# A change to a kernel

A Trainium2 kernel in raw Bass. Each change is traced through the code before it is run; then its result is given, and at the end why.

## The inputs

The reference program's inputs, by name, type and shape:

~~~text
L0_attn_x: float32 [1, 8192, 512]
L0_attn_wq: float32 [512, 512]
L0_attn_bq: float32 [512]
L0_attn_wk: float32 [512, 512]
L0_attn_bk: float32 [512]
L0_attn_wv: float32 [512, 512]
L0_attn_bv: float32 [512]
L0_attn_wbeta: float32 [512, 16]
L0_attn_bbeta: float32 [16]
L0_attn_wo: float32 [512, 512]
L0_attn_bo: float32 [512]
L0_attn_w1: float32 [512, 2048]
L0_attn_b1: float32 [2048]
L0_attn_w2: float32 [2048, 512]
L0_attn_b2: float32 [512]
L0_attn_ln1_scale: float32 [512]
L0_attn_ln2_scale: float32 [512]
L0_ffn_Win: float32 [512, 64]
L0_ffn_bin_: float32 [64]
L0_ffn_W1: float32 [64, 16]
L0_ffn_b1: float32 [64, 16]
L0_ffn_W2: float32 [64, 16]
L0_ffn_b2: float32 [64]
L0_ffn_Wout: float32 [64, 512]
L0_ffn_bout: float32 [512]
~~~

## The kernel

This version passes the check below. Parts that the changes do not touch are left out, as marked.

~~~python
from contextlib import ExitStack
import concourse.bass as bass
import concourse.mybir as mybir
import numpy as np
F32 = mybir.dt.float32
F32R = mybir.dt.float32r
ALU = mybir.AluOpType
ACT = mybir.ActivationFunctionType
AX = mybir.AxisListType
P = 128
D = 512
NF = D // P
HEADS, HD = 16, 32
GROUPS = HEADS // 4
DFF = 2048
NM = DFF // P
TOK = 512
NB = TOK // P
SUP = 1024
CH = 32
NC = SUP // CH
NU = GROUPS * NC
TC = TOK // CH
TU = GROUPS * TC
K2, V2, Q2, P2, B2 = range(5)
# ... lines 26 to 32 stand in the diff
    j = (p % CH)[:, None]
# ... lines 34 to 42 stand in the diff
PROJ = [("b", 0)] + [(k, g4) for g4 in range(GROUPS) for k in ("v", "q", "k")]
PROJ_AT = {kg: j for j, kg in enumerate(PROJ)}
# ... lines 45 to 48 left out
def solver_slots(systems):
    slots = [[] for _ in range(2 * NC * systems)]
    turn = 1200
    for s in range(1, systems):
        steps = [("turn", n, turn) for n in range(GROUPS)]
        for j in range(1, CH - 1):
            w = 3 * (CH - 1 - j) * j + 64
            steps += [("mul", j, w), ("add", j, w)]
        steps += [("back", n, turn) for n in range(GROUPS)]
        begin, end = max(0, 2 * (NC * (s - 1) - 8)), 2 * (NC * s - 8)
        share = sum(w for _, _, w in steps) / (end - begin - 1)
        credit, at = 0, 0
        for half in range(begin, end):
# ... lines 62 to 71 stand in the diff
    NBLK = T // P
    x_v = a["L0_attn_x"].rearrange("a (t b p) d -> (a t) p b d", b=NB, p=P)
    out_v = out.rearrange("a (t b p) d -> (a t) p b d", b=NB, p=P)
    x1_v = x1_d.rearrange("(t b p) d -> t p b d", b=NB, p=P)
    z_v = z_d.rearrange("(t b p) d -> t p b d", b=NB, p=P)
# ... lines 77 to 87 left out
    def heads(b):
        return b.rearrange("p h j -> p (h j)")
    with ExitStack() as top:
        def sems(names):
            return [top.enter_context(nc.semaphore(n)) for n in names.split()]
        def sbuf(stack, name, shape, dt=F32):
            return stack.enter_context(nc.sbuf_tensor(name, shape, dt))
        bank = [top.enter_context(nc.psum_tensor(f"bank{i}", [P, 512], F32)) for i in range(8)]
        cst = sbuf(top, "cst", [P, C_END])
        win = sbuf(top, "win", [P, NF, P])
        wout = sbuf(top, "wout", [P, D])
        w1t = sbuf(top, "w1t", [P, 8])
        b1t = sbuf(top, "b1t", [P, 8])
        w2t = sbuf(top, "w2t", [P, 8])
        bint = sbuf(top, "bint", [P, 1])
        b2t = sbuf(top, "b2t", [P, 1])
        boutb = sbuf(top, "boutb", [P, D])
# ... lines 105 to 113 stand in the diff
        d_x, d_x1, (p_win, p_wout) = sems("d_x0 d_x1"), sems("d_s0 d_s1"), sems("p_win p_wout")
        d_stage = sems(" ".join(f"d_stage{i}" for i in range(8)))
        STAGED2 = 32
        STAGED3 = [48] * 4 + [16] * 4
        with ExitStack() as st:
            kb2 = [sbuf(st, f"kb{i}", [P, TC, GROUPS, CH]) for i in range(2)]
            vb = sbuf(st, "vb", [P, TC, GROUPS, CH])
            qk = sbuf(st, "qk", [P, 2, TC, GROUPS, CH])
            pb = sbuf(st, "pb", [P, TC, GROUPS, CH])
            rawk = sbuf(st, "rawk", [P, TC, GROUPS, CH])
            kbuf = sbuf(st, "kbuf", [P, TC, GROUPS, CH])
            ltb = sbuf(st, "ltb", [P, TC, GROUPS, CH])
            sq = sbuf(st, "sq", [P, TC, CH])
# ... lines 127 to 133 stand in the diff
            wbeta = rawk[:, 0:4, :, :].rearrange("p k g c -> p k (g c)")
            wp["b"] = sbuf(st, "wb_hi", [P, NF, P], F32R), sbuf(st, "wb_lo", [P, NF, P], F32R)
# ... lines 136 to 158 stand in the diff
        v_bn0, v_ag0, v_nm0, v_xb, v_g, v_x1, v_bn1, v_ag1, v_nm1, v_ri, v_h, v_lo = sems(
            "v_bn0 v_ag0 v_nm0 v_xb v_g v_x1 v_bn1 v_ag1 v_nm1 v_ri v_h v_lo")
        v_bs, v_V, v_K, v_nrm, v_rn, v_kn, v_KT, v_kbT, v_lt, v_P, v_wbc, v_wb, v_wlo = sems(
            "v_bs v_V v_K v_nrm v_rn v_kn v_KT v_kbT v_lt v_P v_wbc v_wb v_wlo")
        o_z, o_rs0, o_rs1, o_ri, o_bg, o_pow, o_kb = sems("o_z o_rs0 o_rs1 o_ri o_bg o_pow o_kb")
        def product(e, o, lhs, rhs, first, last):
# ... lines 165 to 167 left out
        def sp_project(e):
# ... lines 169 to 181 left out
            def store_v(t):
                e.wait_ge(v_V, 4 * t + 4)
                e.dma_start(slot(t, V2), chunked(vb[:, :, :, :])).then_inc(d_v, 16)
# ... lines 185 to 187 left out
            def store_k(t):
                e.wait_ge(v_kn, 4 * t + 4)
                e.dma_start(slot(t, K2), chunked(kb2[t % 2][:, :, :, :])).then_inc(d_k, 16)
# ... lines 191 to 193 left out
            def store_gram(t):
                e.wait_ge(v_lt, 16 * t + 16)
                e.dma_start(lt_d[t // 2, :, (t % 2) * TC:(t % 2 + 1) * TC, :, :], ltb[:, :, :, :]).then_inc(d_lts, 16)
                e.wait_ge(v_P, 16 * t + 16)
                e.dma_start(slot(t, P2), chunked(pb[:, :, :, :])).then_inc(d_p, 16)
            def load_weights(i):
                j = i % 8
# ... lines 201 to 206 stand in the diff
            e.dma_start(wbraw[:, :, :], a["L0_attn_wbeta"].rearrange("(k p) h -> p k h", p=P)).then_inc(d_w1, 16)
            for h in range(4):
                e.dma_start(bbeta[32 * h:32 * h + GROUPS, :],
# ... lines 210 to 217 left out
            for i in range(8, 12):
                load_weights(i)
# ... lines 220 to 230 stand in the diff
                store_q(t)
            store_k(NT - 1)
            store_b(NT - 1)
            store_gram(NT - 1)
        def pe_project(e):
# ... lines 236 to 255 left out
            def hidden(t):
                e.wait_ge(a_xT, 4 * t + 4)
                bank_free(WIN_BANK)
                for f in range(NF):
                    m = e.matmul(bank[WIN_BANK][:, :], win[:, f, :], xT1[:, f, :], start=f == 0, stop=f == NF - 1)
                m.then_inc(p_win, 1)
                released[WIN_BANK] = a_relu, 8 * t + 8
            def ffn_out(t):
                e.wait_ge(v_g, 8 * t + 8)
# ... lines 265 to 271 stand in the diff
                kind, g4 = PROJ[j]
                bk, c = (13 * t + j) % 3, slice(g4 * P, (g4 + 1) * P)
# ... lines 274 to 276 left out
                elif t == 0 and g4 == 0:
# ... lines 278 to 337 left out
        def act_project(e):
# ... lines 339 to 351 left out
                             scale=rs_x1[:, NB * t + b:NB * t + b + 1]).then_inc(a_y1, 1)
            def x_turned(t, f):
# ... lines 354 to 359 stand in the diff
                if f == 0:
                    if t:
# ... lines 362 to 364 left out
                e.activation(hT1[0][:, f, :], bank[H_BANK[f]][:, :], ACT.Copy,
                             scale=ln1[:, f:f + 1]).then_inc(a_hi, 1)
            def relus(t, *hs):
                for h in hs:
                    if h == 0:
                        e.wait_ge(p_win, t + 1)
# ... lines 371 to 418 left out
            def split(i):
                e.wait_ge(d_stage[i % 8], 16 * (i // 8 + 1))
                e.activation(pieces1[i][1], stage1[i % 8], ACT.Copy).then_inc(a_whi, 1)
# ... lines 422 to 511 left out
        def dve_project(e):
# ... lines 513 to 522 left out
            def shift0(t):
                e.wait_ge(o_rs0, 2 * t + 2)
                e.scalar_tensor_tensor(nm1[:, :], mv1[0][:, :, 0], -1.0, rs1[:, :],
                                       ALU.mult, ALU.mult).then_inc(v_nm0, 1)
            def add_bout(t, b):
                i = t % 2
                e.wait_ge(a_y0, 4 * t + b + 1)
                if t == 0 and b == 0:
# ... lines 531 to 547 stand in the diff
                    e.wait_ge(p_wout, 4 * t + b + 1)
                    e.wait_ge(v_xb, 4 * t + b + 1)
                    e.tensor_tensor(X[t % 2][:, b, :], bank[6 + b % 2][:, :], X[t % 2][:, b, :],
                                    ALU.add).then_inc(v_x1, 1)
# ... lines 552 to 561 left out
            def shift1(t):
                u = slice(NB * t, NB * t + NB)
                e.wait_ge(o_rs1, 2 * t + 2)
                e.scalar_tensor_tensor(nm_x1[:, u], mv1[1][:, :, 0], -1.0, rs_x1[:, u],
                                       ALU.mult, ALU.mult).then_inc(v_nm1, 1)
                e.tensor_tensor(ri[:, :], rs_x1[:, u], rs_x1[:, u], ALU.mult).then_inc(v_ri, 1)
                e.wait_ge(v_ri, 3 * t + 1)
                e.tensor_tensor(ri[:, :], ri[:, :], mv1[1][:, :, 1], ALU.mult).then_inc(v_ri, 1)
                e.wait_ge(v_ri, 3 * t + 2)
                e.tensor_scalar(ri[:, :], ri[:, :], RMS_EPS, None, ALU.add).then_inc(v_ri, 1)
            def scale_h(t, b):
# ... lines 573 to 575 left out
                e.tensor_scalar(Y[t % 2][:, b, :], Y[t % 2][:, b, :], ri[:, b:b + 1], None,
                                ALU.mult).then_inc(v_h, 1)
            def h_low(t, f):
                e.wait_ge(a_hi, 4 * t + f + 1)
                e.scalar_tensor_tensor(hT1[1][:, f, :], bank[H_BANK[f]][:, :], ln1[:, f:f + 1], hT1[0][:, f, :],
                                       ALU.mult, ALU.subtract).then_inc(v_lo, 1)
            def turn_beta(t):
# ... lines 583 to 585 left out
                e.transpose(flat(bs[:, :, :]), proj[(13 * t) % 2][:, :]).then_inc(v_bs, 1)
            def turn_v(t, g4):
# ... lines 588 to 591 left out
                e.transpose(vb[:, :, g4, :], blocks(proj[n % 2][:, :])).then_inc(v_V, 1)
# ... lines 593 to 598 left out
            def norms(t, g4):
                e.wait_ge(a_sq, 4 * t + g4 + 1)
                e.tensor_reduce(nrm[:, g4 * TC:(g4 + 1) * TC], sq[:, :, :], AX.X, ALU.add).then_inc(v_nrm, 1)
            def scale_k(t, g4):
                u, n = slice(g4 * TC, (g4 + 1) * TC), 4 * t + g4
                K = kb2[t % 2][:, :, g4, :]
# ... lines 605 to 613 stand in the diff
                e.transpose(qk[:, 1, :, g4, :], K).then_inc(v_KT, 1)
            def turn_kb(t, g4):
                e.wait_ge(o_kb, 4 * t + g4 + 1)
                e.transpose(rawk[:, :, g4, :], kbuf[:, :, g4, :]).then_inc(v_kbT, 1)
            def mask(t, n):
                g4, c = n // 4, slice(4 * (n % 4), 4 * (n % 4) + 4)
                gb = bank[6 + n % 2][:, 0:4 * WIDE].rearrange("p (u s i) -> p u s i", s=2, i=CH)
                e.wait_ge(p_gram, 16 * t + n + 1)
                if t:
                    e.wait_ge(d_lts, 16 * t)
                    e.wait_ge(d_p, 16 * t)
                e.tensor_tensor(ltb[:, c, g4, :], gb[:, :, 1, :], gmask[:, 0:1, :].broadcast_to([P, 4, CH]),
# ... lines 626 to 631 stand in the diff
            e.wait_ge(d_par, PAR)
            e.scalar_tensor_tensor(b1t[:, :], w1t[:, :], bint[:, 0:1], b1t[:, :],
                                   ALU.mult, ALU.add).then_inc(v_fold, 1)
# ... lines 635 to 642 left out
            for h in range(4):
                e.tensor_copy(wbeta[:, :, 32 * h:32 * h + GROUPS], wbraw[:, :, h:HEADS:4]).then_inc(v_wbc, 1)
            e.wait_ge(a_wb, 1)
            e.tensor_tensor(wp["b"][1][:, :, :], wbeta, wp["b"][0][:, :, :], ALU.subtract).then_inc(v_wb, 1)
# ... lines 647 to 682 left out
            for t in range(NT):
# ... lines 684 to 704 left out
                if t + 2 < NT:
                    shift0(t + 2)
# ... lines 707 to 712 stand in the diff
                    mask(t - 1, 5)
                turn_v(t, 1)
# ... lines 715 to 781 left out
        def pool_project(e):
# ... lines 783 to 789 left out
            def deviation1(t):
                u = slice(NB * t, NB * t + NB)
                e.wait_ge(v_ag1, t + 1)
                e.tensor_scalar(rs_x1[:, u], mv1[1][:, :, 1], LN_EPS, None, ALU.add).then_inc(o_rs1, 1)
# ... lines 794 to 798 left out
            def betas(t):
# ... lines 800 to 802 left out
                e.tensor_copy(bg1[t % 2][:, :, :], bs[:, :, 0:GROUPS]).then_inc(o_bg, 1)
            def root(t, g4):
                e.wait_ge(v_nrm, 4 * t + g4 + 1)
                u = slice(g4 * TC, (g4 + 1) * TC)
                e.tensor_tensor(nrm[:, u], nrm[:, u], pos_half.broadcast_to([P, TC]), ALU.pow).then_inc(o_pow, 1)
            def beta_k(t, g4):
                e.wait_ge(v_kn, 4 * t + g4 + 1)
# ... lines 810 to 812 left out
                    e.wait_ge(v_kbT, 4 * (t - 1) + g4 + 1)
                else:
# ... lines 815 to 820 stand in the diff
            deviation0(0)
            deviation1(0)
            inverse(0)
            deviation0(1)
            for t in range(NT):
                betas(t)
# ... lines 827 to 836 stand in the diff
                    deviation1(t + 1)
                root(t, 1)
# ... lines 839 to 845 stand in the diff
        with ExitStack() as st:
            wo = sbuf(st, "wo_hi", [P, NF, D], F32R), sbuf(st, "wo_lo", [P, NF, D], F32R)
            bo = sbuf(st, "bo", [P, D])
            ringA = sbuf(st, "ringA", [P, 4, 3, P])
            ringB = sbuf(st, "ringB", [P, 4, 3, P])
            lt = sbuf(st, "lt", [P, NC, GROUPS, CH])
            xt = [sbuf(st, f"xt{i}", [P, NC, GROUPS, CH]) for i in range(2)]
            sysf = sbuf(st, "sysf", [P, GROUPS, CH * (CH + 1)])
            tmp = sbuf(st, "tmp", [P, GROUPS, 16 * 15])
            nR = [sbuf(st, f"nR{i}", [P, GROUPS, CH]) for i in range(2)]
            de = [sbuf(st, f"de{i}", [P, GROUPS, HD]) for i in range(2)]
            sT = [sbuf(st, f"sT{i}", [P, GROUPS, HD]) for i in range(2)]
            oh = sbuf(st, "oT_hi", [P, GROUPS, P], F32R), sbuf(st, "oT_lo", [P, GROUPS, P], F32R)
            x1b = [sbuf(st, f"x1b{i}", [P, D]) for i in range(2)]
            zb = [sbuf(st, f"zb{i}", [P, D]) for i in range(2)]
        stage2 = [b[:, :] for b in x1b + zb]
        RK, RV, RX = range(3)
        RQ, RP, RB = range(3)
        sysb = sysf[:, :, 0:CH * CH].rearrange("p n (i j) -> p n i j", i=CH)
        diagonal = sysf[:, :, :].rearrange("p n (i x) -> p n i x", x=CH + 1)[:, :, :, 0]
        SLOTS = solver_slots(NS)
        SOLVES = 2 * (CH - 2)
        B_WO, B_R, B_DELTA, B_STATE, B_OUT = 0, (1, 3), (4, 5), 6, (7, 2)
        d_bo, d_lt = sems("d_bo d_lt")
# ... lines 870 to 878 stand in the diff
        def pair_bank(q):
# ... lines 880 to 896 stand in the diff
                e.dma_start(ringB[:, c % 4, :, :], heads_d[c, :, Q2:B2 + 1, :]).then_inc(d_B[c % 4], 16)
            def load_x1(blk):
                i = blk % 2
# ... lines 900 to 931 stand in the diff
                    load_x1(blk + 1)
# ... lines 933 to 943 stand in the diff
            def tiles(out, lhsT, rhs, first):
                for n in range(GROUPS):
                    for h in range(4):
                        r = slice(32 * h, 32 * h + 32)
                        m = e.matmul(out[r, n, :], lhsT[r, n, :], rhs[r, n, :], start=first and n == 0, stop=True,
                                     skip_group_check=True)
                return m
            def split(b):
                return b.rearrange("p (n d) -> p n d", n=GROUPS)
            def place(j):
# ... lines 954 to 956 left out
            def values(j):
                tiles(place(j), split(ringA[:, j, RX, :]), split(ringA[:, j, RV, :]), j % 2 == 0)
            def keys(j):
                tiles(split(bank[B_R[j % 2]][:, 0:P]), split(ringA[:, j, RK, :]), split(ringA[:, j, RX, :]),
                      True).then_inc(p_R, 1)
            def ahead(j):
                values(j)
                keys(j)
            def delta(j):
# ... lines 966 to 973 stand in the diff
                for k in ks:
                    f, (x, y) = k // 3, ((0, 0), (0, 1), (1, 0))[k % 3]
                    m = e.matmul(bank[B_WO][:, :], oh[x][:, f, :], wo[y][:, f, :], start=k == 0, stop=k == 11)
# ... lines 977 to 1019 stand in the diff
                        e.reg_add(now, now, 1)
                        delta(j)
                        if j == 0:
                            e.wait_ge(d_B[0], slot_b)
                            e.wait_ge(v_olo, out)
                            e.reg_add(out, out, 4)
                        out_state(j)
                        if j == 0:
                            e.wait_ge(d_A[2], slot_a)
                            e.wait_ge(d_A[3], slot_a)
# ... lines 1030 to 1035 left out
                        elif j == 3:
                            e.wait_ge(d_A[0], next_a)
                            e.wait_ge(d_A[1], next_a)
                            e.reg_add(next_a, next_a, 32)
                            ahead(0)
                        e.wait_ge(a_delta, now)
                        if j < 3:
                            e.wait_ge(d_B[j + 1], slot_b)
# ... lines 1044 to 1050 left out
                        elif j == 1:
                            e.wait_ge(v_olo, out)
                            e.wait_ge(v_z, out)
                            e.reg_add(out, out, 4)
                            out_product(range(0, 4))
                        elif j == 2:
# ... lines 1057 to 1098 stand in the diff
                             ACT.Copy).then_inc(a_delta, 2)
            def state(c):
                e.wait_ge(p_state, c + 1)
# ... lines 1102 to 1109 stand in the diff
                e.wait_ge(d_x1b[i], 16 * (blk // 2 + 1))
                if blk >= 2:
# ... lines 1112 to 1132 stand in the diff
            normalize(NBLK - 1)
        def dve_delta(e):
            def turn(s, n):
                if n == 0:
                    e.wait_ge(d_lt, 16 * (s + 1))
                if s:
                    e.wait_ge(v_back, 4 * (s - 1) + n + 1)
                e.transpose(sysb[:, n, :, :], lt[:, :, n, :].rearrange("p c i -> p i c")).then_inc(v_turn, 1)
            def back(s, n):
                e.wait_ge(v_sol, SOLVES * (s + 1))
                if n == 0:
# ... lines 1144 to 1151 stand in the diff
                tt = tmp[:, 0:3, 0:rows * j].rearrange("p n (i k) -> p n i k", i=rows)
                if kind == "mul":
                    if j == 1:
                        e.wait_ge(v_turn, 4 * s + 4)
                    else:
                        e.wait_ge(v_sol, n)
                    e.tensor_tensor(tt, N[:, :, j + 1:CH, j:j + 1].broadcast_to([P, 3, rows, j]),
                                    N[:, :, j:j + 1, 0:j].broadcast_to([P, 3, rows, j]), ALU.mult).then_inc(v_sol, 1)
                else:
                    e.wait_ge(v_sol, n + 1)
                    e.tensor_tensor(N[:, :, j + 1:CH, 0:j], N[:, :, j + 1:CH, 0:j], tt, ALU.add).then_inc(v_sol, 1)
            def solver(c, half):
                for s, kind, j in SLOTS[2 * c + half]:
                    if kind == "turn":
                        turn(s, j)
                    elif kind == "back":
                        back(s, j)
                    else:
                        solve(s, kind, j)
            def low(q):
                e.wait_ge(a_ohi, q + 1)
# ... lines 1173 to 1193 stand in the diff
                    low(2 * blk - 1)
                if at == 3:
# ... lines 1196 to 1202 left out
        def pool_delta(e):
            def solve(s, kind, j):
                rows, n = CH - 1 - j, (SOLVES + 1) * s + 2 * j - 1
                N = sysb[:, 3, :, :]
                tt = tmp[:, 3, 0:rows * j].rearrange("p (i k) -> p i k", i=rows)
                if kind == "mul":
                    if j == 1:
                        e.wait_ge(v_turn, 4 * s + 4)
                        e.memset(diagonal, 1.0).then_inc(o_sol, 1)
                    else:
                        e.wait_ge(o_sol, n)
                    e.tensor_tensor(tt, N[:, j + 1:CH, j:j + 1].broadcast_to([P, rows, j]),
                                    N[:, j:j + 1, 0:j].broadcast_to([P, rows, j]), ALU.mult).then_inc(o_sol, 1)
                else:
                    e.wait_ge(o_sol, n + 1)
                    e.tensor_tensor(N[:, j + 1:CH, 0:j], N[:, j + 1:CH, 0:j], tt, ALU.add).then_inc(o_sol, 1)
# ... lines 1219 to 1222 left out
            def add_bo(blk):
                i = blk % 2
                e.wait_ge(a_y2, blk + 1)
                if blk == 0:
                    e.wait_ge(d_bo, 16)
# ... lines 1228 to 1236 stand in the diff
                    add_bo(blk - 1)
                solver(c, 0)
                solver(c, 1)
            add_bo(NBLK - 1)
# ... lines 1241 to 1397 left out
        def act_dense(e):
# ... lines 1399 to 1449 left out
            def split(i):
                e.wait_ge(d_stage[i % 8], STAGED3[i % 8] + 16 * (i // 8 + 1))
                e.activation(pieces3[i][1], stage3[i % 8], ACT.Copy).then_inc(a_whi3, 1)
# ... lines 1453 to 1489 left out
        def dve_dense(e):
# ... lines 1491 to 1541 left out
            def split(i):
                e.wait_ge(a_whi3, i + 1)
                e.tensor_tensor(pieces3[i][2], stage3[i % 8], pieces3[i][1], ALU.subtract).then_inc(v_wlo3, 1)
# ... lines 1545 to 1586 left out
        def pool_dense(e):
# ... lines 1588 to 1590 left out
            def add_x1(t, b):
# ... lines 1592 to 1599 left out
                e.tensor_tensor(z[:, b, :], z[:, b, :], b2b[:, :], ALU.add).then_inc(o_sb, 1)
            def deviation(t):
# ... lines 1602 to 1604 left out
                e.tensor_scalar(rs3[:, :], mv3[:, :, 1], LN_EPS, None, ALU.add).then_inc(o_rs3, 1)
                e.wait_ge(o_rs3, 2 * t + 1)
                e.tensor_tensor(rs3[:, :], rs3[:, :], neg_half, ALU.pow).then_inc(o_rs3, 1)
            def add_bout(t, b):
                e.wait_ge(a_y3, 4 * t + b + 1)
                e.tensor_tensor(Z[t % 2][:, b, :], Z[t % 2][:, b, :], boutb[:, :], ALU.add).then_inc(o_xb3, 1)
# ... lines 1611 to 1624 left out
        block = top.enter_context(nc.Block())
        @block.sync
# ... lines 1627 to 1632 stand in the diff
                e.wait_ge(s, 16 * (NT // 2))
            e.drain().then_inc(done1, 1)
            sp_delta(e)
            e.wait_ge(done2, 4)
            for s in d_z:
                e.wait_ge(s, 16 * (NBLK // 2))
# ... lines 1639 to 1641 left out
        def _(e):
            act_project(e)
            e.drain().then_inc(done1, 1)
# ... lines 1645 to 1648 left out
        def _(e):
            dve_project(e)
            e.drain().then_inc(done1, 1)
# ... lines 1652 to 1655 left out
        def _(e):
            pool_project(e)
            e.drain().then_inc(done1, 1)
# ... lines 1659 to 1662 left out
        def _(e):
            pe_project(e)
            e.drain().then_inc(done1, 1)
# ... lines 1666 to 1672 left out
def kernel(**inputs):
# ... lines 1674 to 1679 left out
    arrays, args = {}, {}
    for name in _INS:
        v = _np.ascontiguousarray(inputs[name])
        arrays[f"in_{name}"] = v
        args[name] = nc.dram_tensor(f"in_{name}", v.shape, _mybir.dt.from_np(v.dtype), kind="ExternalInput").ap()
    arrays["consts"] = shape_constants()
    consts = nc.dram_tensor("consts", arrays["consts"].shape, f32, kind="ExternalInput").ap()
    shape = inputs['L0_attn_x'].shape
    T = shape[1]
    out = nc.dram_tensor("out", shape, f32, kind="ExternalOutput").ap()
    x1_d = nc.dram_tensor("x1_scratch", (T, D), f32).ap()
# ... lines 1691 to 1696 stand in the diff
~~~

## The check

Each version is built for the chip and then run in the instruction-level simulator with its race detector on. The run must end, and the outputs must be finite and agree with the reference within bounds. A version can fail by a data race, a semaphore race, a deadlock, NaN or inf, wrong values, a read of memory that it has not written, or a refusal by the build. The simulator fills memory that was never written with NaN and refuses most reads of bytes that still belong to an earlier tile. The race detector takes semaphore waits and drains, with what follows from them, as order. Queue order serves between TensorE's matmuls and transposes, except in the row-tile case below; on another engine it does not order a compute instruction's write after an earlier compute instruction's read, whatever the distance. It also counts as data races, when nothing orders them, two engines on one PSUM bank and 32-partition quadrant, reads included; two matmuls from different row tiles of one tiling mode into one bank and quadrant; and two Pool instructions in which different Q7 cores both read or both write the same 16 partitions, the cores being counted from each operand's start partition. A wait on an engine's compute instruction covers its earlier compute instructions. Most reads of SBUF or PSUM bytes last written under another tensor's name are refused, padding included.

## Change 1, to the kernel above

~~~diff
--- before.py
+++ after.py
@@ -26,7 +26,7 @@
 WIDE = 2 * CH
 LN_EPS, RMS_EPS, NORM_EPS = 1e-5, 1e-6, 1e-6
 SHORT = {"allow_slow_non_contiguous": True}
-C_ID, C_GM, C_BD, C_EYE, C_POW, C_END = 0, 128, 192, 196, 228, 244
+C_ID, C_GM, C_POW, C_END = 0, 128, 192, 204
 def shape_constants():
     c = np.zeros((P, C_END), np.float32)
     p = np.arange(P)
@@ -34,9 +34,7 @@
     i = np.arange(CH)[None, :]
     c[:, C_ID:C_GM] = np.eye(P)
     c[:, C_GM:C_GM + 32] = -1.0 * (j < i)
-    c[:, C_GM + 32:C_BD] = j <= i
-    c[:, C_BD:C_EYE] = (p // 32)[:, None] == np.arange(4)
-    c[:, C_EYE:C_POW] = j == i
+    c[:, C_GM + 32:C_POW] = j <= i
     c[:, C_POW:C_POW + 8] = -0.5
     c[:, C_POW + 8:C_END] = 0.5
     return c
@@ -62,10 +60,10 @@
             credit += share
             while at < len(steps) and (credit > 0 or half == end - 1):
                 credit -= steps[at][2]
-                slots[half].append((s, *steps[at][:2]))
+                slots[half].append((s - 1, *steps[at][:2]))
                 at += 1
     return slots
-def macaron(nc, a, consts, out, x1_d, z_d, heads_d, lt_d):
+def macaron(nc, a, consts, out, x1_d, z_d, heads_d, lt_d, xt_d):
     T = a["L0_attn_x"].shape[1]
     NT, NS = T // TOK, T // SUP
     CHUNKS = NS * NC
@@ -105,9 +103,7 @@
         rs_x1 = sbuf(top, "rs_x1", [P, NBLK])
         nm_x1 = sbuf(top, "nm_x1", [P, NBLK])
         ident = cst[:, C_ID:C_GM]
-        gmask = cst[:, C_GM:C_BD].rearrange("p (s i) -> p s i", s=2)
-        bdmask = cst[:, C_BD:C_EYE]
-        eye = cst[:, C_EYE:C_POW]
+        gmask = cst[:, C_GM:C_POW].rearrange("p (s i) -> p s i", s=2)
         neg_half, pos_half = cst[:, C_POW:C_POW + 4], cst[:, C_POW + 8:C_POW + 9]
         d_par, o_zb2, a_half, v_fold, done1, done2 = sems("d_par o_zb2 a_half v_fold done1 done2")
         PAR = 16 * 15
@@ -127,7 +123,6 @@
             bs = sbuf(st, "bs", [P, TC, CH])
             bg1 = [sbuf(st, f"bg{i}", [P, TC, GROUPS]) for i in range(2)]
             nrm = sbuf(st, "nrm", [P, TU])
-            rn = sbuf(st, "rn", [P, TU])
             stage1 = [every(b[:, 4 * n:4 * n + 4, :, :]) for b in (kbuf, ltb) for n in range(4)]
             wp = {n: (sbuf(st, f"w{n}_hi", [P, NF, D], F32R), sbuf(st, f"w{n}_lo", [P, NF, D], F32R))
                   for n in KINDS}
@@ -136,23 +131,37 @@
             bias = {n: sbuf(st, f"b{n}", [P, GROUPS]) for n in KINDS}
             bbeta = sbuf(st, "bbeta", [P, 1])
             ln1 = sbuf(st, "ln1", [P, NF])
-            wbraw = sbuf(st, "wbraw", [P, NF, HEADS])
             X = [sbuf(st, f"X{i}", [P, NB, D]) for i in range(2)]
             Y = [sbuf(st, f"Y{i}", [P, NB, D]) for i in range(2)]
             xT1 = sbuf(st, "xT", [P, NF, TOK])
             hT1 = sbuf(st, "hT_hi", [P, NF, TOK], F32R), sbuf(st, "hT_lo", [P, NF, TOK], F32R)
             relu1 = [sbuf(st, f"relu{i}", [P, TOK]) for i in range(2)]
-            g1 = [sbuf(st, f"g{i}", [P, TOK]) for i in range(2)]
+            g1 = sbuf(st, "g1", [P, TOK])
             stats1 = [sbuf(st, f"stats{i}", [P, NB, 6]) for i in range(2)]
             mv1 = [sbuf(st, f"mv{i}", [P, NB, 2]) for i in range(2)]
             rs1 = sbuf(st, "rs", [P, NB])
             nm1 = sbuf(st, "nm", [P, NB])
             ri = sbuf(st, "ri", [P, NB])
+            sys0 = sbuf(st, "sys0", [P, CH * (CH + 1)])
+            tmp0 = sbuf(st, "tmp0", [P, 16 * 15])
             proj = [sbuf(st, f"proj{i}", [P, TOK]) for i in range(2)]
+            wbraw = proj[1][:, 0:NF * HEADS].rearrange("p (k h) -> p k h", h=HEADS)
         pieces1 = [(a[f"L0_attn_w{n}"][k * P:(k + 1) * P, :], wp[n][0][:, k, :], wp[n][1][:, k, :])
                    for n in KINDS for k in range(NF)]
         d_w1, d_k, d_v, d_q, d_b, d_p, d_lts = sems("d_w d_k d_v d_q d_b d_p d_lts")
         SMALL1 = 16 * 9
+        AT0, EACH0 = 3, 3
+        lt0 = xT1[:, 0:2, :].rearrange("p f x -> p (f x)").rearrange("p (c i) -> p c i", i=CH)
+        xt0 = xT1[:, 2:4, :].rearrange("p f x -> p (f x)").rearrange("p (c i) -> p c i", i=CH)
+        N0 = sys0[:, 0:CH * CH].rearrange("p (i j) -> p i j", i=CH)
+        diagonal0 = sys0[:, :].rearrange("p (i x) -> p i x", x=CH + 1)[:, :, 0]
+        SOLVES0 = 2 * (CH - 2)
+        d_lt0, d_xt0, v_turn0, v_back0, o_sol0 = sems("d_lt0 d_xt0 v_turn0 v_back0 o_sol0")
+        def group_in(t):
+            n, r = divmod(t - AT0, EACH0)
+            return n if r == 0 and 0 <= n < GROUPS else None
+        def group_out(t):
+            return group_in(t - EACH0)
         p_xt, p_ht, p_proj, p_gram = sems("p_xt p_ht p_proj p_gram")
         a_y0, a_y1, a_xT, a_hi, a_relu, a_ev, a_sq, a_whi, a_wb = sems(
             "a_y0 a_y1 a_xT a_hi a_relu a_ev a_sq a_whi a_wb")
@@ -201,6 +210,17 @@
                 if i >= 8:
                     e.wait_ge(v_wlo, i - 8 + 1)
                 e.dma_start(stage1[j], pieces1[i][0]).then_inc(d_stage[j], 16)
+            def load_system0(t):
+                n = group_in(t)
+                if n is not None:
+                    e.wait_ge(d_lts, 32)
+                    e.wait_ge(p_win, min(t + 2, NT))
+                    e.dma_start(lt0, lt_d[0, :, :, n, :]).then_inc(d_lt0, 16)
+            def store_system0(t):
+                n = group_out(t)
+                if n is not None:
+                    e.wait_ge(v_back0, n + 1)
+                    e.dma_start(xt_d[:, :, n, :].rearrange("c p i -> p c i"), xt0).then_inc(d_xt0, 16)
             load_x(0)
             load_x(1)
             e.wait_ge(o_z, 2)
@@ -220,11 +240,13 @@
             for t in range(NT):
                 if t + 2 < NT:
                     load_x(t + 2)
+                load_system0(t)
                 if t:
                     store_k(t - 1)
                     store_b(t - 1)
                 if t + 1 < NT:
                     store_x1(t + 1)
+                store_system0(t)
                 if t:
                     store_gram(t - 1)
                 store_v(t)
@@ -265,7 +287,7 @@
                 for b in range(NB):
                     bk = 6 + b % 2
                     bank_free(bk)
-                    e.matmul(bank[bk][:, :], g1[t % 2][:, b * P:(b + 1) * P], wout[:, :],
+                    e.matmul(bank[bk][:, :], g1[:, b * P:(b + 1) * P], wout[:, :],
                              start=True, stop=True).then_inc(p_wout, 1)
                     released[bk] = v_x1, 4 * t + b + 1
             def project(t, j):
@@ -354,6 +376,11 @@
                 e.wait_ge(p_xt, 4 * t + f + 1)
                 if t and f == 0:
                     e.wait_ge(p_win, t)
+                if f == 0 and t >= 2:
+                    if group_in(t - 2) is not None:
+                        e.wait_ge(v_turn0, group_in(t - 2) + 1)
+                    if group_out(t - 2) is not None:
+                        e.wait_ge(d_xt0, 16 * (group_out(t - 2) + 1))
                 e.activation(xT1[:, f, :], bank[X_BANK[f]][:, :], ACT.Copy).then_inc(a_xT, 1)
             def h_turned(t, f):
                 e.wait_ge(p_ht, 4 * t + f + 1)
@@ -531,17 +558,16 @@
                     e.wait_ge(a_half, 2)
                 e.tensor_tensor(X[i][:, b, :], X[i][:, b, :], boutb[:, :], ALU.add).then_inc(v_xb, 1)
             def sums(t, *hs):
-                g = g1[t % 2]
                 for h in hs:
                     e.wait_ge(a_relu, 8 * t + h + 1)
                     if h == 0:
-                        if t >= 2:
-                            e.wait_ge(p_wout, 4 * (t - 1))
-                        e.tensor_scalar(g[:, :], relu1[0][:, :], w2t[:, 0:1], b2t[:, 0:1],
+                        if t:
+                            e.wait_ge(p_wout, 4 * t)
+                        e.tensor_scalar(g1[:, :], relu1[0][:, :], w2t[:, 0:1], b2t[:, 0:1],
                                         ALU.mult, ALU.add).then_inc(v_g, 1)
                     else:
                         e.wait_ge(v_g, 8 * t + h)
-                        e.scalar_tensor_tensor(g[:, :], relu1[h % 2][:, :], w2t[:, h:h + 1], g[:, :],
+                        e.scalar_tensor_tensor(g1[:, :], relu1[h % 2][:, :], w2t[:, h:h + 1], g1[:, :],
                                                ALU.mult, ALU.add).then_inc(v_g, 1)
             def add_ffn(t):
                 for b in range(NB):
@@ -605,9 +631,9 @@
                 e.wait_ge(o_pow, n + 1)
                 e.tensor_scalar(nrm[:, u], nrm[:, u], NORM_EPS, None, ALU.add).then_inc(v_rn, 1)
                 e.wait_ge(v_rn, 2 * n + 1)
-                e.reciprocal(rn[:, u], nrm[:, u]).then_inc(v_rn, 1)
+                e.reciprocal(nrm[:, u], nrm[:, u]).then_inc(v_rn, 1)
                 e.wait_ge(v_rn, 2 * n + 2)
-                e.tensor_tensor(K, K, rn[:, u].unsqueeze(2).broadcast_to([P, TC, HD]), ALU.mult).then_inc(v_kn, 1)
+                e.tensor_tensor(K, K, nrm[:, u].unsqueeze(2).broadcast_to([P, TC, HD]), ALU.mult).then_inc(v_kn, 1)
                 e.wait_ge(v_kn, n + 1)
                 if t:
                     e.wait_ge(p_gram, 16 * (t - 1) + 4 * g4 + 4)
@@ -626,6 +652,18 @@
                                 ALU.mult).then_inc(v_lt, 1)
                 e.tensor_tensor(pb[:, c, g4, :], gb[:, :, 0, :], gmask[:, 1:2, :].broadcast_to([P, 4, CH]),
                                 ALU.mult).then_inc(v_P, 1)
+            def system0(t):
+                n = group_out(t)
+                if n is not None:
+                    e.wait_ge(o_sol0, SOLVES0 * (n + 1))
+                    e.wait_ge(p_win, min(t + 2, NT))
+                    e.transpose(xt0.rearrange("p c i -> p i c"), N0).then_inc(v_back0, 1)
+                n = group_in(t)
+                if n is not None:
+                    e.wait_ge(d_lt0, 16 * (n + 1))
+                    if n:
+                        e.wait_ge(v_back0, n)
+                    e.transpose(N0, lt0.rearrange("p c i -> p i c")).then_inc(v_turn0, 1)
             def split(i):
                 e.wait_ge(a_whi, i + 1)
                 e.tensor_tensor(pieces1[i][2], stage1[i % 8], pieces1[i][1], ALU.subtract).then_inc(v_wlo, 1)
@@ -707,6 +745,7 @@
                     add_bout(t + 2, 0)
                 if t + 1 < NT:
                     sums(t + 1, 4, 5)
+                system0(t)
                 turn_k(t, 0)
                 if t:
                     mask(t - 1, 4)
@@ -815,6 +854,26 @@
                     e.wait_ge(v_wlo, 12)
                 e.tensor_tensor(kbuf[:, :, g4, :], kb2[t % 2][:, :, g4, :],
                                 bg1[t % 2][:, :, g4:g4 + 1].broadcast_to([P, TC, HD]), ALU.mult).then_inc(o_kb, 1)
+            def solve0(n, k):
+                j, base = k // 2 + 1, SOLVES0 * n
+                rows = CH - 1 - j
+                tt = tmp0[:, 0:rows * j].rearrange("p (i k) -> p i k", i=rows)
+                if k == 0:
+                    e.wait_ge(v_turn0, n + 1)
+                    e.memset(diagonal0, 1.0)
+                if k:
+                    e.wait_ge(o_sol0, base + k)
+                if k % 2 == 0:
+                    e.tensor_tensor(tt, N0[:, j + 1:CH, j:j + 1].broadcast_to([P, rows, j]),
+                                    N0[:, j:j + 1, 0:j].broadcast_to([P, rows, j]), ALU.mult).then_inc(o_sol0, 1)
+                else:
+                    e.tensor_tensor(N0[:, j + 1:CH, 0:j], N0[:, j + 1:CH, 0:j], tt, ALU.add).then_inc(o_sol0, 1)
+            def system0(t, place):
+                for n in range(GROUPS):
+                    at = 4 * (t - AT0 - EACH0 * n) + place - 2
+                    if 0 <= at < 10:
+                        for k in range(6 * at, 6 * at + 6):
+                            solve0(n, k)
             e.memset(b2t[:, :], 0.0).then_inc(o_zb2, 1)
             e.memset(wbeta, 0.0).then_inc(o_z, 1)
             e.memset(bbeta[:, :], 0.0).then_inc(o_z, 1)
@@ -827,10 +886,12 @@
                 if t:
                     beta_k(t - 1, 2)
                     root(t - 1, 3)
+                system0(t, 0)
                 if t + 2 < NT:
                     deviation0(t + 2)
                 if t:
                     beta_k(t - 1, 3)
+                system0(t, 1)
                 root(t, 0)
                 beta_k(t, 0)
                 if t + 1 < NT:
@@ -839,7 +900,9 @@
                 if t + 1 < NT:
                     inverse(t + 1)
                 beta_k(t, 1)
+                system0(t, 2)
                 root(t, 2)
+                system0(t, 3)
             beta_k(NT - 1, 2)
             root(NT - 1, 3)
             beta_k(NT - 1, 3)
@@ -870,9 +933,8 @@
         d_A, d_B = sems("d_A0 d_A1 d_A2 d_A3"), sems("d_B0 d_B1 d_B2 d_B3")
         d_x1b, d_z = sems("d_xb0 d_xb1"), sems("d_z0 d_z1")
         p_R, p_delta, p_state, p_o, p_wo = sems("p_R p_delta p_state p_o p_wo")
-        a_wohi, a_R0, a_delta, a_state, a_y2, a_ohi = sems(
-            "a_wohi a_R0 a_delta a_state a_y2 a_ohi")
-        v_wolo, v_turn, v_sol, v_back, v_olo, v_z = sems("v_wolo v_turn v_sol v_back v_olo v_z")
+        a_wohi, a_delta, a_state, a_y2, a_ohi = sems("a_wohi a_delta a_state a_y2 a_ohi")
+        v_turn, v_sol, v_back, v_olo, v_z = sems("v_turn v_sol v_back v_olo v_z")
         o_s0, o_sol, o_yb = sems("o_s0 o_sol o_yb")
         def pair_half(b, q):
             return b[:, :, q % 2 * 2 * CH:(q % 2 + 1) * 2 * CH]
@@ -880,17 +942,23 @@
             return bank[B_OUT[q % 2]][:, 0:2 * P].rearrange("p (n t) -> p n t", n=GROUPS)
         def sp_delta(e):
             def load_system(s):
-                if s:
-                    e.wait_ge(v_turn, 4 * s)
+                if s >= 2:
+                    e.wait_ge(v_turn, 4 * (s - 1))
                 e.dma_start(lt[:, :, :, :], lt_d[s]).then_inc(d_lt, 16)
             def load_a(c):
+                chunk = c if c < CHUNKS else c - 4
+                s = chunk // NC
                 if c >= 4:
                     e.wait_ge(p_R, c - 3)
-                if c % NC == 0:
-                    e.wait_ge(v_back, 4 * (c // NC) + 4)
-                e.dma_start(ringA[:, c % 4, RK:RV + 1, :], heads_d[c, :, K2:V2 + 1, :]).then_inc(d_A[c % 4], 16)
-                e.dma_start(ringA[:, c % 4, RX, :],
-                            xt[(c // NC) % 2][:, c % NC, :, :].rearrange("p n i -> p (n i)")).then_inc(d_A[c % 4], 16)
+                if s and c % NC == 0:
+                    e.wait_ge(v_back, 4 * s)
+                e.dma_start(ringA[:, c % 4, RK:RV + 1, :], heads_d[chunk, :, K2:V2 + 1, :]).then_inc(d_A[c % 4], 16)
+                if s:
+                    e.dma_start(ringA[:, c % 4, RX, :],
+                                xt[s % 2][:, chunk % NC, :, :].rearrange("p n i -> p (n i)")).then_inc(d_A[c % 4], 16)
+                else:
+                    e.dma_start(ringA[:, c % 4, RX, :],
+                                xt_d[chunk].rearrange("p n i -> p (n i)")).then_inc(d_A[c % 4], 16)
             def load_b(c):
                 if c >= 4:
                     e.wait_ge(p_o, c - 3)
@@ -900,32 +968,36 @@
                 if blk >= 2:
                     e.wait_ge(a_y2, blk - 1)
                 elif blk == 0:
-                    e.wait_ge(v_wolo, 4)
+                    e.wait_ge(v_z, 16)
                 e.dma_start(x1b[i][:, :], x1_d[blk * P:(blk + 1) * P, :]).then_inc(d_x1b[i], 16)
             def store_z(blk):
                 e.wait_ge(v_z, 8 * blk + 16)
                 e.dma_start(z_d[blk * P:(blk + 1) * P, :], zb[blk % 2][:, :]).then_inc(d_z[blk % 2], 16)
-            load_system(0)
+            for c in range(2):
+                load_a(c)
+            load_b(0)
+            for c in range(2, 4):
+                load_a(c)
+            for c in range(1, 4):
+                load_b(c)
             for k in range(NF):
                 e.dma_start(stage2[k], a["L0_attn_wo"][k * P:(k + 1) * P, :]).then_inc(d_stage[k], 16)
+            load_system(1)
             e.dma_start(bo[:, :], row(a["L0_attn_bo"], D)).then_inc(d_bo, 16)
-            load_system(1)
-            for c in range(4):
-                load_b(c)
-            for c in range(6):
+            for c in range(4, 6):
                 load_a(c)
             load_x1(0)
             load_x1(1)
             for blk in range(NBLK + 1):
                 c = 4 * blk
-                if c % NC == 0 and c // NC + 2 < NS:
-                    load_system(c // NC + 2)
-                if c + 6 < CHUNKS:
+                if c + 6 < CHUNKS + 2:
                     load_a(c + 6)
                 if c + 4 < CHUNKS:
                     load_b(c + 4)
-                if c + 7 < CHUNKS:
+                if c + 7 < CHUNKS + 2:
                     load_a(c + 7)
+                if c % NC == 12 and c // NC + 2 < NS:
+                    load_system(c // NC + 2)
                 if blk >= 2:
                     store_z(blk - 2)
                 if 1 <= blk and blk + 1 < NBLK:
@@ -933,11 +1005,11 @@
                 if c + 5 < CHUNKS:
                     load_b(c + 5)
                     load_b(c + 6)
-                if c + 8 < CHUNKS:
+                if c + 8 < CHUNKS + 2:
                     load_a(c + 8)
                 if c + 7 < CHUNKS:
                     load_b(c + 7)
-                if c + 9 < CHUNKS:
+                if c + 9 < CHUNKS + 2:
                     load_a(c + 9)
             store_z(NBLK - 1)
         def pe_delta(e):
@@ -966,8 +1038,8 @@
                 tiles(place(j), nR[j % 2], sT[j % 2], False).then_inc(p_delta, 1)
             def out_state(j):
                 tiles(outputs(j), sT[j % 2], split(ringB[:, j, RQ, :]), j % 2 == 0)
-            def state(j, first=False):
-                tiles(split(bank[B_STATE][:, 0:P]), split(ringB[:, j, RB, :]), de[j % 2], first).then_inc(p_state, 1)
+            def state(j):
+                tiles(split(bank[B_STATE][:, 0:P]), split(ringB[:, j, RB, :]), de[j % 2], False).then_inc(p_state, 1)
             def out_delta(j):
                 tiles(outputs(j), de[j % 2], split(ringB[:, j, RP, :]), False).then_inc(p_o, 1)
             def out_product(ks):
@@ -977,43 +1049,19 @@
                     if k == 11:
                         m.then_inc(p_wo, 1)
             e.wait_ge(done1, 5)
+            e.wait_ge(o_s0, 1)
+            e.matmul(bank[B_STATE][:, 0:P], heads(sT[0][:, :, :]), heads(sT[0][:, :, :]), start=True, stop=True)
             for j in range(2):
                 e.wait_ge(d_A[j], 32)
                 ahead(j)
-            for j in range(4):
-                if j:
-                    e.wait_ge(a_state, 2 * j)
-                else:
-                    e.wait_ge(o_s0, 1)
-                    e.wait_ge(a_R0, 1)
-                delta(j)
-                e.wait_ge(d_B[j], 16)
-                out_state(j)
-                if j == 0:
-                    e.wait_ge(d_A[2], 32)
-                    ahead(2)
-                elif j == 1:
-                    keys(3)
-                elif j == 3:
-                    e.wait_ge(d_A[0], 64)
-                    ahead(0)
-                e.wait_ge(a_delta, 2 * j + 2)
-                state(j, j == 0)
-                out_delta(j)
-                if j == 0:
-                    e.wait_ge(d_A[3], 32)
-                    values(3)
-                elif j == 3:
-                    e.wait_ge(d_A[1], 64)
-                    ahead(1)
             with e.register("now") as now, e.register("out") as out, e.register("slot_a") as slot_a, \
                     e.register("next_a") as next_a, e.register("slot_b") as slot_b:
-                e.reg_mov(now, 8)
+                e.reg_mov(now, 1)
                 e.reg_mov(out, 4)
-                e.reg_mov(slot_a, 64)
-                e.reg_mov(next_a, 96)
-                e.reg_mov(slot_b, 32)
-                with nc.Fori(1, NBLK - 1, 1, engines=bass.OrderedEngineSet([mybir.EngineType.PE]),
+                e.reg_mov(slot_a, 32)
+                e.reg_mov(next_a, 64)
+                e.reg_mov(slot_b, 16)
+                with nc.Fori(0, NBLK, 1, engines=bass.OrderedEngineSet([mybir.EngineType.PE]),
                              hint_back_edge=True, head_slot={mybir.EngineType.PE: 0}):
                     for j in range(4):
                         e.wait_ge(a_state, now)
@@ -1057,42 +1105,15 @@
                             out_product(range(8, 12))
                         else:
                             ahead(1)
-            for j in range(4):
-                c = CHUNKS - 4 + j
-                e.wait_ge(a_state, 2 * c)
-                delta(j)
-                e.wait_ge(d_B[j], 16 * NBLK)
-                if j == 0:
-                    e.wait_ge(v_olo, 2 * c - 4)
-                out_state(j)
-                if j == 0:
-                    e.wait_ge(d_A[2], 32 * NBLK)
-                    ahead(2)
-                elif j == 1:
-                    keys(3)
-                elif j == 2:
-                    out_product(range(4, 8))
-                e.wait_ge(a_delta, 2 * c + 2)
-                state(j)
-                out_delta(j)
-                if j == 0:
-                    e.wait_ge(d_A[3], 32 * NBLK)
-                    values(3)
-                elif j == 1:
-                    e.wait_ge(v_olo, 2 * c - 2)
-                    e.wait_ge(v_z, 2 * c - 2)
-                    out_product(range(0, 4))
-                elif j == 2:
-                    out_product(range(8, 12))
-            e.wait_ge(v_olo, 2 * CHUNKS)
-            e.wait_ge(v_z, 2 * CHUNKS)
+            e.wait_ge(v_olo, 2 * CHUNKS + 8)
+            e.wait_ge(v_z, 2 * CHUNKS + 8)
             out_product(range(12))
         def act_delta(e):
             def keys(c):
                 e.wait_ge(p_R, c + 1)
                 m = e.activation(heads(nR[c % 2][:, :, :]), bank[B_R[c % 2]][:, 0:P], ACT.Copy, scale=-1.0)
                 if c == 0:
-                    m.then_inc(a_R0, 1)
+                    m.then_inc(a_state, 2)
             def delta(c):
                 e.wait_ge(p_delta, c + 1)
                 e.activation(heads(de[c % 2][:, :, :]), bank[B_DELTA[(c // 2) % 2]][:, c % 2 * P:(c % 2 + 1) * P],
@@ -1102,8 +1123,7 @@
                 e.activation(heads(sT[(c + 1) % 2][:, :, :]), bank[B_STATE][:, 0:P], ACT.Copy).then_inc(a_state, 2)
             def high(q):
                 e.wait_ge(p_o, 2 * q + 2)
-                if q >= 2:
-                    e.wait_ge(p_wo, q // 2)
+                e.wait_ge(p_wo, q // 2 + 1)
                 e.activation(pair_half(oh[0], q), pair_bank(q), ACT.Copy).then_inc(a_ohi, 1)
             def normalize(blk):
                 i = blk % 2
@@ -1112,21 +1132,25 @@
                     e.wait_ge(d_z[i], 16 * (blk // 2))
                 e.activation(zb[i][:, :], x1b[i][:, :], ACT.Identity, bias=nm_x1[:, blk:blk + 1],
                              scale=rs_x1[:, blk:blk + 1]).then_inc(a_y2, 1)
-            e.wait_ge(done1, 5)
-            for k in range(NF):
+            def split_wo(k):
                 e.wait_ge(d_stage[k], STAGED2 + 16)
                 e.activation(wo[0][:, k, :], stage2[k], ACT.Copy).then_inc(a_wohi, 1)
+            e.wait_ge(done1, 5)
+            e.wait_ge(o_s0, 1)
             keys(0)
             for c in range(CHUNKS):
                 blk, at = divmod(c, 4)
+                if at == 3:
+                    high(2 * blk)
                 delta(c)
                 if c + 1 < CHUNKS:
                     keys(c + 1)
                 if at == 0 and blk:
                     high(2 * blk - 1)
-                if at == 3:
-                    high(2 * blk)
                 state(c)
+                if c == 0:
+                    for k in range(NF):
+                        split_wo(k)
                 if at == 0 and blk:
                     normalize(blk - 1)
             high(CHUNKS // 2 - 1)
@@ -1144,8 +1168,8 @@
                     e.wait_ge(o_sol, (SOLVES + 1) * (s + 1))
                     if s >= 2:
                         for j in range(4):
-                            e.wait_ge(d_A[j], 32 * (NC // 4) * (s - 1))
-                e.transpose(xt[s % 2][:, :, n, :].rearrange("p c i -> p i c"), sysb[:, n, :, :]).then_inc(v_back, 1)
+                            e.wait_ge(d_A[j], 32 * (NC // 4) * s)
+                e.transpose(xt[(s + 1) % 2][:, :, n, :].rearrange("p c i -> p i c"), sysb[:, n, :, :]).then_inc(v_back, 1)
             def solve(s, kind, j):
                 rows, n = CH - 1 - j, SOLVES * s + 2 * (j - 1)
                 N = sysb[:, 0:3, :, :]
@@ -1173,21 +1197,16 @@
                 e.tensor_tensor(pair_half(oh[1], q), pair_bank(q), pair_half(oh[0], q), ALU.subtract).then_inc(v_olo, 4)
             def add_out(blk):
                 i = blk % 2
-                e.wait_ge(p_wo, blk + 1)
+                e.wait_ge(p_wo, blk + 2)
                 e.wait_ge(o_yb, blk + 1)
                 e.tensor_tensor(zb[i][:, :], bank[B_WO][:, :], zb[i][:, :], ALU.add).then_inc(v_z, 8)
             e.wait_ge(done1, 5)
-            e.memset(tmp[:, 0, 0:1], 0.0).then_inc(v_z, 8)
-            for n in range(GROUPS):
-                turn(0, n)
-            for j in range(1, CH - 1):
-                solve(0, "mul", j)
-                solve(0, "add", j)
-            for n in range(GROUPS):
-                back(0, n)
+            e.memset(oh[0][:, :, :], 0.0)
+            e.memset(oh[1][:, :, :], 0.0).then_inc(v_olo, 8)
             for k in range(NF):
                 e.wait_ge(a_wohi, k + 1)
-                e.tensor_tensor(wo[1][:, k, :], stage2[k], wo[0][:, k, :], ALU.subtract).then_inc(v_wolo, 1)
+                m = e.tensor_tensor(wo[1][:, k, :], stage2[k], wo[0][:, k, :], ALU.subtract)
+            m.then_inc(v_z, 16)
             for c in range(CHUNKS):
                 blk, at = divmod(c, 4)
                 if at == 0 and blk:
@@ -1228,9 +1247,6 @@
                 e.tensor_tensor(zb[i][:, :], zb[i][:, :], bo[:, :], ALU.add).then_inc(o_yb, 1)
             e.wait_ge(done1, 5)
             e.memset(sT[0][:, :, :], 0.0).then_inc(o_s0, 1)
-            for j in range(1, CH - 1):
-                solve(0, "mul", j)
-                solve(0, "add", j)
             for c in range(CHUNKS):
                 blk, at = divmod(c, 4)
                 if at == 1 and blk:
@@ -1627,6 +1643,7 @@
         def _(e):
             sp_project(e)
             e.wait_ge(done1, 4)
+            e.wait_ge(d_xt0, 16 * GROUPS)
             for s in (d_k, d_v, d_q, d_b, d_p, d_lts):
                 e.wait_ge(s, 16 * NT)
             for s in d_x1:
@@ -1691,6 +1708,7 @@
     z_d = nc.dram_tensor("z_scratch", (T, D), f32).ap()
     heads_d = nc.dram_tensor("heads_scratch", (T // CH, P, 5, GROUPS * CH), f32).ap()
     lt_d = nc.dram_tensor("lt_scratch", (T // SUP, P, NC, GROUPS, CH), f32).ap()
-    macaron(nc, args, consts, out, x1_d, z_d, heads_d, lt_d)
+    xt_d = nc.dram_tensor("xt_scratch", (NC, P, GROUPS, CH), f32).ap()
+    macaron(nc, args, consts, out, x1_d, z_d, heads_d, lt_d, xt_d)
     r = _run(nc, [arrays], core_ids=[0])
     return r.results[0]["out"]
~~~

### Trace

1. The hunks in order.
   - Constants shrink: C_POW=192, C_END=204, and `bdmask` and `eye` go.
   - `solver_slots` stores `s - 1`. `macaron` takes `xt_d`.
   - `rn` goes and `wbraw` becomes a view of `proj[1]`. `g1` is single, and `sys0` and `tmp0` are new.
   - `lt0`/`xt0` are views of `xT1`. The new semaphores are `d_lt0 d_xt0 v_turn0 v_back0 o_sol0`.
   - SP gains `load_system0`/`store_system0`, ACT gains waits in `x_turned`, and DVE gains `system0`.
   - `sums` uses one `g1`, and the reciprocal runs in place in `nrm`. Pool gains `solve0`/`system0`.
   - In phase two, `a_R0` and `v_wolo` go. `load_system`, `load_a` and the SP order change.
   - PE peels become a full loop with a seed matmul on `B_STATE`. ACT `high` and `split_wo` move.
   - DVE starts with `oh` memsets and `v_z` +16, and `add_out` waits `p_wo` blk+2. Pool loses its first solve. SP waits `d_xt0`, and `xt_scratch` is added.

2. Constants: column 192..199 is -0.5 and 200..203 is 0.5. `neg_half` is 192:196 and `pos_half` is 200:201, so both stay inside. Closed.

3. Space in phase one, per partition, taking T=8192 (the last group leaves at t=15, so NT must be at least 16).
   - The nine 8 KiB head buffers are 72 KiB, `sq` and `bs` 4, the k/v/q weights 48, the beta weights 4, X and Y 32, `xT` 8, `hT` 16, relu 4, `g1` 2 and `proj` 4. The sum is 194 KiB = 198656 bytes.
   - The small ones are 512+256+48+4+16+192+64+48 = 1140, plus `sys0` 4224 and `tmp0` 960, giving 204980.
   - The outer stack is 816+6144+96+8+512 = 7576. The total is 212556.
   - Rounding small tensors to 32 bytes adds about 212, giving 212768. The Trainium skill's SBUF page gives about 208 KiB usable, 212992. It fits narrowly.

4. Does `wbraw` in `proj[1]` collide? Its readers are the `v_wbc` copies, which feed `wb_lo` through `v_wb`. `proj[1]` is first refilled at projection j=1, after the beta projection j=0. The PE wait on `v_wb` is in a left-out part, but the beta product needs that operand.

5. `xT1` borrowing at t=3.
   - SP waits `p_win` 5 (hidden(4) done) and loads `lt0`. `d_lts` 32 covers the grams of t=0,1, the only two issued by then.
   - DVE waits `d_lt0` 16 and writes `N0`. `x_turned(5,0)` waits `v_turn0` 1.
   - At t=6 DVE waits `o_sol0` 60, writes `xt0`, and SP stores after `v_back0` 1. `x_turned(8,0)` waits `d_xt0` 16.
   - At t=15, `min(17,16)`=16 for `p_win`. All bytes are protected. DVE has already passed `sums(t+1,4,5)`, which needs that `p_win`. The ACT order around `x_turned` is left out.

6. Pool solve: t=3 places 2,3 give at=0,1; t=4 gives 2..5; t=5 gives 6..9. That is 60 increments, equal to SOLVES0. The un-incremented `memset(diagonal0)` is covered by the later `o_sol0` wait. The next system's first `tmp0` write follows `v_turn0` n+1, issued after DVE waited 60n. Diagonal index 31*33=1023 is in range, and rows*j peaks at 240. Closed.

7. In-place `nrm`: the multiply reads it and `e.wait_ge(v_kn, n + 1)` follows at once, so the next `norms` write is ordered. `g1` is rewritten only after `p_wout` 4t, which is ffn_out(t-1) complete. Placement of `add_ffn` is left out.

8. Shifted solver indices: slot s'=0 is real system 1. `load_system(1)` gives `d_lt` 16 and `turn(0)` waits 16. `load_a` of system s waits `v_back` 4s, produced by s'=s-1. `back(2)` rewrites xt[1], last read for chunks up to 63: 16 per slot, 32*16=512 = 32*8*2. Closed.

9. PE loop with `now`=1.
   - At c=0, `a_state`≥1 is met by keys(0)'s 2. Then `a_delta`≥2 is met by delta(0). At c=1, `a_state`≥3 is met by 4. A middle c needs 2c+1 and gets 2c+2.
   - In the last trip `ahead(0)` waits `d_A[0]` 32*(NBLK+1). The dummy loads at c=CHUNKS and CHUNKS+1 supply it, and the same holds for slot 1. Nobody reads their products.
   - The seed product of zeros sets bank 6 and the bits, and queue order puts it before state(0).

10. `out`=4. Block 0 needs `v_olo` 4 and 8, met by the memset's 8, and `v_z` 8, met by `m.then_inc(v_z, 16)`. Block 1 needs `v_olo` 12 (low(0)) and 16, with `v_z` 16. Block 2 needs `v_z` 24, which is add_out(0). The dummy product makes `p_wo` 1, so `add_out(blk)` rightly waits blk+2. `high(0)` waits `p_wo` 1 from chunk 2, before delta(3), so there is no cycle. The final wait 2*CHUNKS+8 = 8*NBLK+8 equals 16+8(NBLK-1), which is add_out(NBLK-2).

11. Who else waits on `v_z`? `load_x1(0)` waits 16, which is the end of the `wo` split. `store_z` keeps `e.wait_ge(v_z, 8 * blk + 16)`. Before, the start value was 8 and `add_out(blk)` brought 8*blk+16. Now the start is 16 and `add_out(blk)` brings 8*blk+24. The store's threshold is one block early.

12. Is the early store ordered some other way? For blk 0, SP waits 16, already met by the weight split. Other waits before it are `p_R` 12 and `p_o` 9. Whether those imply add_out(0) depends on left-out DVE lines. For the last block no such doubt remains. `store_z(NBLK - 1)` waits 8*NBLK+8, reached by add_out(NBLK-2). Add_out(NBLK-1) comes only after PE's last `out_product(range(12))`, which itself starts on that same `v_z` value. Nothing orders SP's read of `zb[(NBLK-1)%2]` before or after DVE's write of it.

13. The new `xt_d` path: stores counted by `d_xt0` 64 are waited by SP before `sp_delta`, so its loads are ordered. Stage buffers are guarded by `v_z` 16.

14. Weighing: the premature `store_z` is certain on every schedule for the last block. The DMA read of `zb` is unordered against DVE's `add_out`, and z would also miss its product. The narrow space total and unseen placements are only possibilities. A data race is the forecast.

Verdict before the run: it fails with a data race (chance of passing: 4 in 100).

### Result

The version was refused by the build.

~~~text
AssertionError: memset: ap has dtype dt.float32r, which MEMSET cannot write (the compiler back end fails NEFF generation with NCC_IXCG864, an ISA check); memset a float32 bitcast of the access pattern instead, ap.bitcast(dt.float32), which fills it with the constant's float32 bits (a float32r matmul truncates the low 12 mantissa bits of whatever the tile holds)
  line 1712, in kernel: macaron(nc, args, consts, out, x1_d, z_d, heads_d, lt_d, xt_d)
  line 1665, in macaron: @block.vector
  line 1669, in _: dve_delta(e)
  line 1204, in dve_delta: e.memset(oh[0][:, :, :], 0.0)
~~~

## Trying a fix

The message refuses `e.memset(oh[0][:, :, :], 0.0)` in `dve_delta`: `oh` holds two `F32R` tiles, and MEMSET cannot write float32r. The change added that memset, and the next line makes the same slip on `oh[1]`. Both zeros are needed, because the dummy product of the first trip reads both tiles. A repair can clear the same bytes through a float32 view; zero has the same bits either way, and the tiles must stay float32r for the matmuls. No other printed memset writes an `F32R` tile. The build stopped before the fault of steps 11 to 13 could show: `v_z` now starts at 16, so `add_out(blk)` brings 8*blk+24, while `store_z` still waits 8*blk+16. Its threshold has to rise by 8.

~~~diff
--- before.py
+++ after.py
@@ -972,5 +972,5 @@
                 e.dma_start(x1b[i][:, :], x1_d[blk * P:(blk + 1) * P, :]).then_inc(d_x1b[i], 16)
             def store_z(blk):
-                e.wait_ge(v_z, 8 * blk + 16)
+                e.wait_ge(v_z, 8 * blk + 24)
                 e.dma_start(z_d[blk * P:(blk + 1) * P, :], zb[blk % 2][:, :]).then_inc(d_z[blk % 2], 16)
             for c in range(2):
@@ -1202,6 +1202,6 @@
                 e.tensor_tensor(zb[i][:, :], bank[B_WO][:, :], zb[i][:, :], ALU.add).then_inc(v_z, 8)
             e.wait_ge(done1, 5)
-            e.memset(oh[0][:, :, :], 0.0)
-            e.memset(oh[1][:, :, :], 0.0).then_inc(v_olo, 8)
+            e.memset(oh[0][:, :, :].bitcast(F32), 0.0)
+            e.memset(oh[1][:, :, :].bitcast(F32), 0.0).then_inc(v_olo, 8)
             for k in range(NF):
                 e.wait_ge(a_wohi, k + 1)
~~~

The float32 views keep tiles, bytes and the `v_olo` count of 8, so the refusal should go. `store_z(blk)` again waits for `add_out(blk)`, the event it waited for before the change; the last one needs 8*NBLK+16, exactly the final total, so no cycle appears. The allocations were already accepted. What remains is risk in the rest of the DVE code and the Pool and PE code not yet built, and in the borrowing of `xT1`, whose surroundings are partly left out. A pass is more likely than not. Chance of passing: 70 in 100.

The patched version passed the check.

The run confirms that the float32 views cure the refusal and that the raised threshold passes with them; the patched version was not run on a chip. The `store_z` hunk was not run alone, so its fault rests on the printed counts and is not proven by a run. No intended order or count is given up: `store_z(blk)` waits for `add_out(blk)` again, and the dummy product stays. The try names steps 11 to 13 for the `store_z` fault; steps 11 and 12 tell it, and step 13 is about the `xt_d` path and the stage buffers.

## Why change 1 failed

The deciding rule comes from the message, which also names the bitcast as the remedy. Before the change `oh` was written by the ACT copy in `high` and the DVE subtraction in `low`, and the printed memsets filled plain F32 buffers. The new ones are there because the PE loop now starts at block 0, before any output exists.

On a chip. The build refuses this version, so no program exists and nothing reaches a chip.

The trace in hindsight. Step 10 went wrong. It took the new memsets as a source of counts ("met by the memset's 8") and did not check that their operand is legal; the counts themselves stay as they are in the patched version. Step 1 listed them as "`oh` memsets" without their dtype, although the declaration of `oh` is printed.

The fault of steps 11 and 12 stands on the printed lines, but no run showed it. Step 12 left out one wait in its list for block 0: `load_x1(2)` waits for `a_y2` 1 before `store_z(0)`. That wait does not order the store after `add_out(0)`, because `add_bo(0)`, which `add_out(0)` waits for through `o_yb`, itself waits for `a_y2` 1.

Step 14 ranked it first as certain on every schedule, but an illegal operand is met earlier, while the instruction is built.

To carry over. When a change adds a memset, look up the declared dtype of the tile it fills. By the message, MEMSET cannot write a float32r pattern; a memset of its float32 bitcast fills the same bytes.
